# A change to a kernel

A Trainium2 kernel in raw Bass. Each change is traced through the code before it is run; then its result is given, and at the end why.

## The inputs

The reference program's inputs, by name, type and shape:

~~~text
L0_attn_hidden_states: float32 [4, 1024, 256]
L0_attn_Wq: float32 [256, 256]
L0_attn_bq: float32 [256]
L0_attn_Wk: float32 [256, 256]
L0_attn_bk: float32 [256]
L0_attn_Wv: float32 [256, 256]
L0_attn_bv: float32 [256]
L0_attn_Wo: float32 [256, 256]
L0_attn_bo: float32 [256]
L0_attn_emb_rel_k: float32 [1, 9, 16]
L0_attn_emb_rel_v: float32 [1, 9, 16]
L0_ffn_gate_w: float32 [256, 8]
L0_ffn_gate_b: float32 [8]
L0_ffn_w1: float32 [8, 256, 1024]
L0_ffn_w3: float32 [8, 256, 1024]
L0_ffn_w2: float32 [8, 1024, 256]
~~~

## The kernel

This version passes the check below. Parts that the changes do not touch are left out, as marked.

~~~python
import concourse.bass as bass
from concourse import mybir
from contextlib import ExitStack
F32 = mybir.dt.float32
BF16 = mybir.dt.bfloat16
F16 = mybir.dt.float16
ALU = mybir.AluOpType
ACT = mybir.ActivationFunctionType
AX = mybir.AxisListType
P = 128
NB, L, E = 4, 1024, 256
H, D = 16, 16
T = NB * L
NT = T // P
TB = L // P
KC = E // P
CH = 512
NC = T // CH
CT = CH // P
W = 4
# ... lines 21 to 29 left out
SIDE = P // 2
# ... lines 31 to 38 left out
TS = 2 * P
XE = E + 4
NS = 2 * T // TS + X - 1
# ... lines 42 to 45 left out
ST = TS // P
# ... lines 47 to 51 left out
def scratch(nc):
    def dram(name, shape, dt):
        return nc.dram_tensor(name, shape, dt, kind="Internal").ap()
    return dict(
        xn=dram("xn_rows", [T + ST * P, E], F32),
# ... lines 57 to 61 left out
        slots=dram("slot_table", [NS * TS, 4], F32),
        moe=dram("expert_sums", [T + ST * P, E], F32),
    )
def held_over(nc, ctx, stacks):
    def sb(name, shape, dt=F32):
        return ctx.enter_context(nc.sbuf_tensor(name, shape, dt))
    def sem(name):
        return ctx.enter_context(nc.semaphore(name))
# ... lines 70 to 74 left out
    rows = sb("rows", [P, 2, CT, XE])
    spare_rows = rows[:, 1].rearrange("p i e -> p (i e)")
    tab = spare_rows[:, 0:4 * NS * ST].rearrange("p (n f) -> p n f", f=4)
    cols = [spare_rows[:, (4 + i) * NS * ST:(5 + i) * NS * ST] for i in range(3)]
    ws = big[:, 0:2 * KC * F].rearrange("p (m k f) -> p m k f", m=2, k=KC)
    return dict(
        wo=big[:, 2 * KC * F:].rearrange("p (k e) -> p k e", k=KC), bob=spare_rows[:, 7 * NS * ST:7 * NS * ST + E],
        rv=spare_rows[:, 7 * NS * ST + E:7 * NS * ST + E + D], c_in=sem("c_in"),
        tab=tab, token=cols[0].bitcast(mybir.dt.int32), mine=cols[1], gate=cols[2],
        tab_in=sems("tab_in"), token_ok=sem("token_ok"),
        w2s=w2s, area=area, w_in=sems("w_in"),
        kw=big[:].rearrange("p (u e) -> p u e", u=2), ws=ws, rows=rows,
        xr=rows[:, 0].rearrange("p (u i) e -> p u i e", u=2),
# ... lines 88 to 90 left out
        up=sb("up", [P, 2, NS]), down=sb("down", [P, 2, NS]),
# ... lines 92 to 101 left out
def stores_out(nc, ctx, held):
    def sem(name):
        return ctx.enter_context(nc.semaphore(name))
    return dict(
        part=[held["area"][:, i].bitcast(F16).rearrange("p (a t) -> p a t", a=2 * KC) for i in range(PARTS)],
        vrow=held["area"][:, 2].rearrange("p (i e) -> p i e", i=CT), rows=held["rows"],
        st_xn=sem("st_xn"), st_rows=sem("st_rows"), st_v=sem("st_v"), st_pad=sem("st_pad"),
        st_part=[sem(f"st_part{i}") for i in range(PARTS)])
def load_stack(eng, dr, stacks, g, u, row, came):
    for dst, src, parts in ((stacks["qs"], dr["sq"], Q_PARTS), (stacks["ks"], dr["sk"], K_PARTS)):
# ... lines 112 to 114 left out
def gather_rows(nc, dr, xr, token, came, s, u):
    for i in range(ST):
        nc.gpsimd.indirect_dma_start(
            out=xr[:, u, i, 0:E], out_offset=None, in_=dr["xn"],
            in_offset=bass.IndirectOffsetOnAxis(ap=token[:, s * ST + i:s * ST + i + 1], axis=0)).then_inc(came[u], 16)
def load_window(eng, dr, t, qw, kw, came):
    q_v = dr["q"].rearrange("(n p) e -> n p e", p=P)
    k_v = dr["k"][0:T, :].rearrange("(n p) e -> n p e", p=P)
    eng.dma_start(qw, q_v[t]).then_inc(came, 16)
    eng.dma_start(kw, bass.AP(k_v[t].tensor, k_v[t].offset, [[E, P], [1, NM * E]])).then_inc(came, 16)
def norm_and_project(nc, c, dr, x, Wq, bq, Wk, bk, Wv, bv, rel_k, gate_w, gate_b, band, logits, size, w1, w3, wsum, stacks, stores, held):
    with ExitStack() as ctx:
# ... lines 127 to 130 left out
        def sem(name):
            return ctx.enter_context(nc.semaphore("a_" + name))
# ... lines 133 to 158 left out
        qrow, krow = (stores["rows"][:, i, :, 0:E] for i in range(2))
# ... lines 160 to 192 left out
        with nc.Block() as block:
            @block.sync
            def _(sp):
# ... lines 196 to 198 left out
                for i, src in enumerate((bq, bk)):
                    sp.dma_start(bcol[:, i, :], src.rearrange("(k p) -> p k", p=P),
                                 allow_slow_non_contiguous=True).then_inc(w_in, 16)
                    sp.dma_start(brow[:, i, :], src.rearrange("(o e) -> o e", o=1).broadcast_to([P, E])).then_inc(w_in, 16)
                sp.dma_start(bvb[:], bv.rearrange("(o e) -> o e", o=1).broadcast_to([P, E])).then_inc(w_in, 16)
# ... lines 204 to 207 left out
                sp.dma_start(gb[:], gate_b.rearrange("(o e) -> o e", o=1).broadcast_to([P, X])).then_inc(w_in, 16)
                sp.wait_ge(const_ok, 1)
                for a in (dr["k"], dr["v"]):
                    for r in (0, W + T):
                        sp.dma_start(a[r:r + W, :], zpad[:]).then_inc(st_pad, 16)
                rows_xn = dr["xn"][0:T].rearrange("(n i p) e -> n p i e", p=P, i=CT)
# ... lines 214 to 218 left out
                def put_part(n, b, u, p):
                    sp.wait_ge(part_ok[p], n + 1)
                    for a, parts in enumerate((dr["sq"], dr["sk"])):
                        for k in range(KC):
                            rows = parts[p, b, 2 * k:2 * k + 2, :, :, u * CH:(u + 1) * CH].rearrange("g h d c -> (g h d) c")
                            sp.dma_start(rows, part[p][:, a * KC + k, :]).then_inc(st_part[p], 16)
                def chunk(n, u, b):
                    if n == EARLY - 1:
                        for p in range(PARTS):
                            sp.wait_ge(st_part[p], 16 * 2 * KC * 2)
                        load_stack(sp, dr, stacks, 0, 0, 0, stacks["in1"])
# ... lines 230 to 232 left out
                    sp.dma_start(rows_view(dr["v"], W)[n], vrow).then_inc(st_v, 16)
                    sp.wait_ge(krow_ok, n + 1)
                    sp.dma_start(rows_view(dr["q"])[n], qrow).then_inc(st_rows, 16)
                    sp.dma_start(rows_view(dr["k"], W)[n], krow).then_inc(st_rows, 16)
# ... lines 237 to 246 left out
            def _(pool):
# ... lines 248 to 261 left out
                nc.gpsimd.tensor_tensor(rk[:], relk[:].rearrange("p (m o) -> p m o", o=1).broadcast_to([P, NM, 8]),
                                        hmask[:].rearrange("p (o h) -> p o h", o=1).broadcast_to([P, NM, 8]),
                                        ALU.mult).then_inc(const_ok, 1)
            @block.vector
            def _(dve):
                def normed(n):
# ... lines 268 to 275 left out
                    nc.vector.tensor_tensor(mv[:, 0, :], st[:, :, 1], st[:, :, 4], ALU.add)
                    nc.vector.tensor_tensor(mv[:, 1, :], st[:, :, 1], st[:, :, 4], ALU.subtract)
                    link(nc.vector.tensor_tensor(mv[:, 2, :], st[:, :, 2], st[:, :, 5], ALU.add), 2)
                    nc.vector.tensor_scalar(mv[:, 0, :], mv[:, 0, :], 0.5, None, ALU.mult)
                    nc.vector.tensor_scalar(mv[:, 2, :], mv[:, 2, :], 1.0 / E, EPS, ALU.mult, ALU.add)
                    link(nc.vector.scalar_tensor_tensor(out=mv[:, 1, :], in0=mv[:, 1, :], scalar=0.25, in1=mv[:, 1, :],
                                                        op0=ALU.mult, op1=ALU.mult), 3)
                    nc.vector.tensor_tensor(std[:], mv[:, 1, :], mv[:, 2, :], ALU.add).then_inc(var_ok, 1)
# ... lines 284 to 291 left out
                def values(n):
                    dve.wait_ge(v_ok, n + 1)
                    after(dve, st_v, 16 * n)
                    for u in range(2):
                        src = pv[:, u, :].rearrange("p (i e) -> p i e", i=2)
                        b = bvb[:].rearrange("p (o e) -> p o e", o=1).broadcast_to([P, 2, E])
                        last = nc.vector.tensor_tensor(vrow[:, 2 * u:2 * u + 2, :], src, b, ALU.add)
                    last.then_inc(v_out, 1)
                def relative(n):
                    dve.wait_ge(rel_ok, n + 1)
                    for i in range(CT):
                        o = (i % 2) * RG
                        nc.vector.tensor_tensor(logits[:, n * CT + i, :], pv[:, i // 2, o + RELW:o + RG], gb[:], ALU.add)
                        src = pv[:, i // 2, o:o + RELW].rearrange("p (c m h) -> p c m h", c=2, m=NM)
                        for k in range(KC):
                            last = nc.vector.tensor_tensor(
                                band[:, n * CT + i, :, k * 8:(k + 1) * 8], src[:, k, :, :],
                                c["edge"][:, n * CT + i, :].rearrange("p (m o) -> p m o", o=1).broadcast_to([P, NM, 8]),
                                ALU.add)
                    last.then_inc(rel_out, 1)
                def first_maximum(n, j):
                    k = early_turn(n, j)
                    if k is not None:
# ... lines 315 to 317 left out
                        nc.vector.tensor_tensor_reduce(
                            out=seen[:], in0=ph[:], in1=c["hide"][:, at:at + CH], scale=1.0, scalar=LOW,
                            op0=ALU.add, op1=ALU.max, accum_out=first_most[:, half, h, row:row + 1]).then_inc(first_ok, 1)
                def chunk(n, u, b):
# ... lines 322 to 331 left out
                    for a in range(2):
                        rows = slice(a * KC, (a + 1) * KC)
                        last = nc.vector.scalar_tensor_tensor(out=part[1][:, rows, :], in0=qkT[:, rows, :], scalar=size[:, a:a + 1],
                                                              in1=part[0][:, rows, :], op0=ALU.mult, op1=ALU.subtract)
# ... lines 336 to 339 left out
                def sizes():
                    steps = [0]
                    def then(ins):
                        steps[0] += 1
                        ins.then_inc(size_ok, 1)
                        dve.wait_ge(size_ok, steps[0])
                    dve.wait_ge(square_ok, 2)
                    dve.wait_ge(norm_ok, 1)
                    then(nc.vector.scalar_tensor_tensor(out=bound[:], in0=pv[:, 0, :].rearrange("p (a e) -> p a e", a=2),
                                                        scalar=float(E), in1=bound[:], op0=ALU.mult, op1=ALU.add))
# ... lines 350 to 352 left out
                    then(nc.vector.scalar_tensor_tensor(out=most[:, 3:4], in0=most[:, 1:2], scalar=2.0, in1=most[:, 2:3],
                                                        op0=ALU.mult, op1=ALU.add))
# ... lines 355 to 362 left out
                    nc.vector.tensor_scalar(size[:, 2:3], size[:, 2:3], float(D) ** -0.5, None, ALU.mult).then_inc(most_ok, 1)
# ... lines 364 to 368 left out
            def _(act):
# ... lines 370 to 375 left out
                def chunk(n, u, b):
# ... lines 377 to 391 left out
                    for a in range(2):
                        rows = slice(a * KC, (a + 1) * KC)
                        last = nc.scalar.activation(part[0][:, rows, :], qkT[:, rows, :], ACT.Copy, scale=size[:, a:a + 1])
# ... lines 395 to 509 left out
class Route:
    def __init__(self, nc, ctx, logits, dst, meta, spare, table, iota_e, slot_expert):
        def sb(name, shape, dt=F32):
            return ctx.enter_context(nc.sbuf_tensor("r_" + name, shape, dt))
        def sem(name):
            return ctx.enter_context(nc.semaphore("r_" + name))
        I32 = mybir.dt.int32
        self.nc, self.logits, self.dst, self.meta, self.spare = nc, logits, dst, meta, spare
        self.table, self.iota_e, self.slot_expert = table, iota_e, slot_expert
        self.iota_k = sb("iota_k", [P, T // TS])
        self.iota_s = sb("iota_s", [P, NS])
        self.iota_i = sb("iota_i", [P, NS], I32)
# ... lines 522 to 527 left out
        self.first = sb("first", [P, 2, NT])
# ... lines 529 to 535 left out
        self.over = sb("over", [P, X, T // TS])
        self.slots = sb("slots", [P, X])
# ... lines 538 to 541 left out
        self.where = sb("where", [P, 2, NT])
        self.past = sb("past", [P, NS, X])
# ... lines 544 to 547 left out
    def constants(self, pool):
        nc = self.nc
        count = [0]
        def then(ins):
            count[0] += 1
            ins.then_inc(self.made, 1)
            pool.wait_ge(self.made, count[0])
        then(nc.gpsimd.iota(self.iota_i[:], [[1, NS]], base=0, channel_multiplier=0))
        then(nc.gpsimd.memset(self.tri[:], 1.0))
        then(nc.gpsimd.memset(self.ones[:], 1.0))
        then(nc.gpsimd.affine_select(out=self.tri[:], in_=self.tri[:], compare_op=ALU.is_gt, fill=0.0, base=0,
                                     pattern=[[1, P]], channel_multiplier=-1))
# ... lines 560 to 563 left out
        then(nc.gpsimd.tensor_copy(self.spare[:], self.iota_t[:, NT:NT + 1]))
# ... lines 565 to 576 left out
    def choose(self, dve):
        nc = self.nc
        iota_e, first, hot, rest, scan, ends = self.iota_e, self.first, self.hot, self.rest, self.scan, self.ends
        place, meta, eg, m, slot_expert = self.place, self.meta, self.eg, self.m, self.slot_expert
        def then(ins):
            self.steps += 1
            ins.then_inc(self.chain, 1)
            dve.wait_ge(self.chain, self.steps)
        def over_x(a):
            return a.rearrange("p (n o) -> p n o", o=1).broadcast_to([P, NT, X])
        def over_n(a):
            return a.rearrange("p (o e) -> p o e", o=1).broadcast_to([P, NT, X])
        dve.wait_ge(self.made, self.CONST)
        then(nc.vector.tensor_scalar(self.iota_k[:], self.iota_i[:, 0:T // TS], float(TS), None, ALU.mult))
        for k, src in ((0, self.logits), (1, rest)):
            then(nc.vector.tensor_reduce(m[:, k, :], src[:], AX.X, ALU.max))
            then(nc.vector.tensor_tensor(self.eq, src[:], over_x(m[:, k, :]), ALU.is_equal))
            then(nc.vector.scalar_tensor_tensor(out=self.cand, in0=self.eq, scalar=-float(X), in1=over_n(iota_e[:]),
                                                op0=ALU.mult, op1=ALU.add))
            then(nc.vector.tensor_reduce(first[:, k, :], self.cand, AX.X, ALU.min))
            then(nc.vector.tensor_scalar_add(first[:, k, :], first[:, k, :], float(X)))
            then(nc.vector.tensor_tensor(hot[:, k], over_n(iota_e[:]), over_x(first[:, k, :]), ALU.is_equal))
            if k == 0:
                then(nc.vector.scalar_tensor_tensor(out=rest[:], in0=hot[:, 0], scalar=FAR, in1=self.logits[:],
                                                    op0=ALU.mult, op1=ALU.add))
        nc.vector.tensor_tensor(self.chosen[:], hot[:, 0], hot[:, 1], ALU.add).then_inc(self.chosen_ok, 1)
        nc.vector.tensor_tensor(self.gap[:], m[:, 1, :], m[:, 0, :], ALU.subtract).then_inc(self.gap_ok, 1)
    def settle(self, dve):
        nc = self.nc
        iota_e, first, hot, rest, scan, ends = self.iota_e, self.first, self.hot, self.rest, self.scan, self.ends
        place, meta, eg, m, slot_expert = self.place, self.meta, self.eg, self.m, self.slot_expert
        def then(ins):
            self.steps += 1
            ins.then_inc(self.chain, 1)
        def over_x(a):
            return a.rearrange("p (n o) -> p n o", o=1).broadcast_to([P, NT, X])
        def over_n(a):
            return a.rearrange("p (o e) -> p o e", o=1).broadcast_to([P, NT, X])
        KMAX = T // TS
        dve.wait_ge(self.eg_ok, 1)
        then(nc.vector.tensor_scalar_add(self.sg[:], eg[:], 1.0))
        yield
        then(nc.vector.tensor_copy(meta[:, :, 3], first[:, 0, :]))
        yield
        then(nc.vector.reciprocal(rest[:, :, 0], self.sg[:]))
        yield
        then(nc.vector.tensor_tensor(meta[:, :, 1], eg[:], rest[:, :, 0], ALU.mult))
        yield
        then(nc.vector.tensor_tensor(meta[:, :, 2], rest[:, :, 0], meta[:, :, 1], ALU.subtract))
        yield
        dve.wait_ge(self.count_ok, 1)
        total = self.counts[:, 1]
        then(nc.vector.tensor_copy(scan[:, 0], total))
        yield
        a, step = 0, 1
        while step < NT:
            then(nc.vector.tensor_copy(scan[:, 1 - a, 0:step, :], scan[:, a, 0:step, :]))
            yield
            then(nc.vector.tensor_tensor(scan[:, 1 - a, step:, :], scan[:, a, step:, :], scan[:, a, 0:NT - step, :], ALU.add))
            yield
            a, step = 1 - a, 2 * step
        then(nc.vector.tensor_tensor(self.over[:], scan[:, a, NT - 1, :].rearrange("p (e o) -> p e o", o=1).broadcast_to([P, X, KMAX]),
                                     self.iota_k[:].rearrange("p (o k) -> p o k", o=1).broadcast_to([P, X, KMAX]), ALU.is_gt))
        yield
        then(nc.vector.tensor_reduce(self.slots[:], self.over[:], AX.X, ALU.add))
        yield
        then(nc.vector.tensor_copy(ends[:, 0, :], self.slots[:]))
        yield
        b, step = 0, 1
        while step < X:
            then(nc.vector.tensor_copy(ends[:, 1 - b, 0:step], ends[:, b, 0:step]))
            yield
            then(nc.vector.tensor_tensor(ends[:, 1 - b, step:], ends[:, b, step:], ends[:, b, 0:X - step], ALU.add))
            yield
            b, step = 1 - b, 2 * step
        then(nc.vector.tensor_tensor(self.start[:], ends[:, b, :], self.slots[:], ALU.subtract))
        yield
        then(nc.vector.tensor_scalar(self.start[:], self.start[:], float(TS), None, ALU.mult))
        yield
        then(nc.vector.tensor_tensor(place[:], scan[:, a], total, ALU.subtract))
        yield
        then(nc.vector.tensor_tensor(place[:], place[:], self.counts[:, 0], ALU.add))
        yield
        then(nc.vector.tensor_tensor(place[:], place[:], over_n(self.start[:]), ALU.add))
        yield
        for k in range(2):
            then(nc.vector.tensor_tensor(self.pick[:, k], hot[:, k], place[:], ALU.mult))
            yield
            then(nc.vector.tensor_reduce(self.where[:, k, :], self.pick[:, k], AX.X, ALU.add))
            yield
        then(nc.vector.tensor_tensor(self.past[:], self.iota_s[:].rearrange("p (s o) -> p s o", o=1).broadcast_to([P, NS, X]),
                                     ends[:, b, :].rearrange("p (o e) -> p o e", o=1).broadcast_to([P, NS, X]), ALU.is_ge))
        yield
        then(nc.vector.tensor_reduce(slot_expert[:], self.past[:], AX.X, ALU.add))
        yield
        then(nc.vector.tensor_scalar_min(slot_expert[:], slot_expert[:], float(X - 1)))
# ... lines 673 to 678 stand in the diff
    X1 = TB * HG
    FOLDS = 4
    MLEAD = 9
    AHEAD = 46
    LEADS = [AHEAD - XS] + [min(12 + 2 * (g - 1), 20) for g in range(1, NG)]
    TURN0, TURN1 = 22, 59
    HALF = X1 // 2
    FIRST_ROWS = 2 * MROWS * HG
    COUNT_AT, SETTLE_AT = 1, 2
    NEAR_AT, BATCH = 4, 3
    B1, B2, BP = 2, 3, 4
    SUMS = 5
    SPREAD_AT = 26
    N_SUMS = -(-(NT + ST) // SUMS)
    with ExitStack() as ctx:
        def sb(name, shape, dt=F32):
            return ctx.enter_context(nc.sbuf_tensor("t_" + name, shape, dt))
        def ps(name, shape, dt=F32):
            return ctx.enter_context(nc.psum_tensor("t_" + name, shape, dt))
        def sem(name):
            return ctx.enter_context(nc.semaphore("t_" + name))
        def sems(name):
            return [sem(f"{name}{i}") for i in range(2)]
        qs, ks, in1, in2 = stacks["qs"], stacks["ks"], stacks["in1"], stacks["in2"]
        lows, highs = slice(0, ROWS), slice(SIDE, STACK + ROWS)
        vx = sb("vx", [P, 2, TB, HG * VW])
        vv = held["area"][:, 0].rearrange("p (u i v) -> p u i v", u=2, v=HG * D)
        pr = sb("pr", [P, BP, HG, CH])
        mx = sb("mx", [P, HG, TB])
        seen = held["area"][:, 3].bitcast(BF16).rearrange("p (u l) -> p u l", u=2)
        mparts = sb("mparts", [P, 4, HG, TB], F16)
        mt = sb("mt", [2 * HG * TB, P], F16)
        ot = sb("ot", [P, CH])
        zero = sb("zero", [P, ST, XE])
        tab, token, tab_in, token_ok = (held[n] for n in ("tab", "token", "tab_in", "token_ok"))
        CHUNK = 8 * ST
        qw = stores["vrow"][:, 0:2, :]
# ... lines 716 to 722 stand in the diff
        s1 = ps("s1", [P, B1, L])
        s2 = ps("s2", [P, B2, CH])
        po = ps("po", [P, CH])
        vin, pad_ok, vx_ok = sems("vin"), sem("pad_ok"), sem("vx_ok")
        zeros_ok, both_ok = sem("zeros_ok"), sem("both_ok")
        s1_ok, mx_ok, chain, mparts_ok, mt_ps_ok, mt_ok, m_in = (
            sem("s1_ok"), sem("mx_ok"), sem("chain"), sem("mparts_ok"), sem("mt_ps_ok"), sem("mt_ok"), sem("m_in"))
        s2_ok, exp_ok, pv_ok, ot_ok, otT_ok, oa_ok = (
            sem("s2_ok"), sem("exp_ok"), sem("pv_ok"), sem("ot_ok"), sem("otT_ok"), sem("oa_ok"))
        N_STACK = 2 * ROWS // D
        ws, wh, wl, xr, xh, xl, up, down = (held[n] for n in ("ws", "wh", "wl", "xr", "xh", "xl", "up", "down"))
        x_in, ws_in, xt_ps, xt_ok, xl_ok, wh_ok, wl_ok = (
            held[n] for n in ("x_in", "ws_in", "xt_ps", "xt_ok", "xl_ok", "wh_ok", "wl_ok"))
        w2s, w_in = held["w2s"], held["w_in"]
        ones = sb("ones", [2 * X, P])
        diag = sb("diag", [2 * X, 2 * X])
        wmax = sb("wmax", [2 * X, 1])
        bound = sb("bound", [P, 2, X])
        slot_is = sb("slot_is", [P, NS, X])
        picked = sb("picked", [P, NS, X])
        slot_bound = sb("slot_bound", [P, 2, NS])
        ones_ok, wt_ok, wb_ok, setup, up_ok, near_ok = (
            sem("ones_ok"), sem("wt_ok"), sem("wb_ok"), sem("setup"), sem("up_ok"), sem("near_ok"))
        W_TURN, B_TURN, X_TURN = 6, 14, 24
        vd = dr["v"][W:W + T, :].rearrange("(b i p) (g v) -> b g p i v", p=P, i=TB, v=HG * D)
        def turn(u, n):
            return (u * XS + n) % B2
        def freed(g, u, n):
            return g * XS + n - 2 + (1 if u == 0 and n < 2 else 0)
        def value_turn(k):
            half, i = k // TB, k % TB
            return half * TB * HG + max(3 * i + 11, HG * (i + 1) + 2)
        def first_passed(g, n):
            if g == 0 and n < TURN0:
                return XS + LEADS[0] + -(-(2 - LEADS[0]) * (n + 1) // TURN0)
            if g == 0:
                return XS + 2 + min(-(-XS * (n + 1 - TURN0) // (TURN1 - TURN0)),
                                    XS + max(0, -(-(LEADS[1] - 2) * (n + 1 - TURN1) // (XS - TURN1))))
            more = LEADS[min(g + 1, NG - 1)]
            return min(NG * XS, XS * (g + 1) + LEADS[g] + -(-(XS + more - LEADS[g]) * (n + 1) // XS))
        def rows_turn(g):
            return XS - MLEAD if g else TURN1
        def rows_tile(g, half=1):
            if g == 0:
                return (first_passed(0, TURN0) + 1) // 2
            return (first_passed(g - 1, rows_turn(g - 1)) + 1) // 2
        def tile_of(n):
            return n // CT % HG, n // HALF * CT + n % CT
        def far_pieces(tile, half):
            pieces = []
            for r in range(2):
                first = tile * P + r * SIDE - W
                a, b = max(first, half * CH), min(first + SIDE + 2 * W, half * CH + CH)
                if a < b:
                    pieces.append((r, a - half * CH, b - a, a - (tile * P - W)))
            return pieces
        route = Route(nc, ctx, logits, dst, meta, spare, table, iota_e, slot_expert)
        with nc.Block() as block:
            @block.sync
            def _(sp):
                def load1(g, u):
                    load_stack(sp, dr, stacks, g, u, 0, in1)
                def load_values(b, gg, u):
                    sp.dma_start(vv[:, u], vd[b, gg]).then_inc(vin[u], 16)
                def load2(g, b, gg, u):
                    load_values(b, gg, u)
                    load_stack(sp, dr, stacks, g, u, STACK, in2)
                def half_maximum(u, half):
                    sp.wait_ge(mt_ok, half + 1)
                    for j in range(MROWS):
                        for h in range(HG):
                            row = (j * HG + h) * TB + half * CT
                            sp.dma_start(qs[SIDE + j:SIDE + j + 1, u, h, half * CH:(half + 1) * CH].rearrange("o (i t) -> o i t", t=P),
                                         mt[row:row + CT, :]).then_inc(m_in, 16)
                def maximum(g, u):
                    sp.wait_ge(mt_ok, g + 2)
# ... lines 799 to 805 stand in the diff
                for p in range(PARTS):
                    sp.wait_ge(stores["st_part"][p], 16 * 2 * KC * NC)
                load_values(0, 0, 0)
                half_maximum(0, 0)
                load2(1, 0, 1, 1)
                def step(g, b2, g2, u, more1=True, more2=True):
                    maximum(g + 1, 1 - u)
                    if more1:
                        sp.wait_ge(s1_ok, X1 * (g + 2) - HALF)
                        load1(g + 3, 1 - u)
                    if more2:
                        sp.wait_ge(pv_ok, 2 * TB * (g + 1))
                        load2(g + 2, b2, g2, u)
                sp.wait_ge(s1_ok, X1 - HALF)
                load1(2, 0)
# ... lines 821 to 828 stand in the diff
                for r in range(NB - 2):
                    for v in range(4):
                        step(4 * r + 2 + v, r + 1, v, v % 2)
                        piece = slice((4 * r + v) * SUMS, min((4 * r + v + 1) * SUMS, NT + ST))
                        if piece.start < NT + ST:
                            sp.dma_start(sums[:, piece], zero[:, 0:1, 0:E].broadcast_to(
                                [P, piece.stop - piece.start, E])).then_inc(sums_out, 16)
                step(10, 3, 0, 0)
                step(11, 3, 1, 1)
                step(12, 3, 2, 0)
                step(13, 3, 3, 1, more1=False)
                step(14, 0, 0, 0, more1=False, more2=False)
                sp.wait_ge(sums_out, 16 * N_SUMS)
                def expert(s):
                    return sp.value_load(table[0:1, s:s + 1], min_val=0, max_val=X - 1)
                def load_split(s, m):
                    sp.dma_start(ws[:, m], (w1, w3)[m][expert(s)].rearrange("(k p) f -> p k f", p=P)).then_inc(ws_in[m], 16)
                def load_second(s):
                    sp.dma_start(w2s[:, s], w2[expert(s)].rearrange("(k p) f -> p k f", p=P)).then_inc(w_in[s], 16)
                sp.wait_ge(band_ok, NT)
# ... lines 849 to 855 stand in the diff
                sp.wait_ge(vx_ok, NG)
                load_second(0)
                load_second(1)
                c_in, rv = held["c_in"], held["rv"]
                sp.dma_start(held["wo"], Wo.rearrange("(k p) e -> p k e", p=P)).then_inc(c_in, 16)
                sp.dma_start(held["bob"], bo.rearrange("(o e) -> o e", o=1).broadcast_to([P, E])).then_inc(c_in, 16)
                for m in range(NM):
                    r = m * (H // 2)
                    sp.dma_start(rv[r:r + H // 2, :], rel_v[0, m:m + 1, :].broadcast_to([H // 2, D])).then_inc(c_in, 16)
                for m in range(2):
                    sp.wait_ge(wl_ok, NPC * (m + 1))
                    load_split(1, m)
            @block.gpsimd
            def _(pool):
                nc.gpsimd.memset(vx[:], 0.0).then_inc(pad_ok, 1)
                pool.wait_ge(pad_ok, 1)
                nc.gpsimd.memset(vx[:].rearrange("p u i (h v) -> p (u i h) v", v=VW)[:, :, D:D + 1], 1.0).then_inc(pad_ok, 1)
                route.constants(pool)
                nc.gpsimd.memset(zero[:], 0.0).then_inc(zero_ok, 1)
                pool.wait_ge(zero_ok, 1)
                nc.gpsimd.tensor_copy(zero[:, 0, E:E + 1], spare[:])
                nc.gpsimd.tensor_scalar(zero[:, 1, E:E + 1], spare[:], float(P), None, ALU.add).then_inc(zero_ok, 1)
                def products(t, u, k):
                    pool.wait_ge(win_in[u], 32 * (k + 1))
                    held = kw[:, u, :].rearrange("p (m e) -> p m e", m=NM)
                    nc.gpsimd.tensor_tensor(held, held, qw[:, u:u + 1, :].broadcast_to([P, NM, E]), ALU.mult).then_inc(mul_ok, 1)
                def fold(t, u):
                    terms = kw[:, u, :].rearrange("p (q d) -> p q d", d=D)
                    pool.wait_ge(mul_ok, t + 1)
                    for f in range(FOLDS):
                        w = D >> (f + 1)
                        if f < FOLDS - 1:
                            nc.gpsimd.tensor_tensor(terms[:, :, 0:w], terms[:, :, 0:w], terms[:, :, w:2 * w],
                                                    ALU.add).then_inc(fold_ok, 1)
                            pool.wait_ge(fold_ok, (FOLDS - 1) * t + f + 1)
                        else:
                            nc.gpsimd.tensor_tensor(dot[:, u, :].rearrange("p (q o) -> p q o", o=1), terms[:, :, 0:w],
                                                    terms[:, :, w:2 * w], ALU.add).then_inc(sum_ok, 1)
                    pool.wait_ge(sum_ok, t + 1)
                def add_to_band(t, u):
                    scores = band[:, t, :, :].rearrange("p m h -> p (m h)")
                    nc.gpsimd.tensor_tensor(scores, scores, dot[:, u, :], ALU.add).then_inc(band_ok, 1)
# ... lines 898 to 909 stand in the diff
                pool.wait_ge(route.dst_ok, 1)
                for t in range(NT):
                    if t % BATCH == 0:
                        pool.wait_ge(mparts_ok, NEAR_AT + 2 + t // BATCH)
                    products(t, t % 2, t // 2)
                    fold(t, t % 2)
                    if t < NT - 2:
                        load_window(pool, dr, t + 2, qw[:, t % 2, :], kw[:, t % 2, :], win_in[t % 2])
                    add_to_band(t, t % 2)
                    if t % BATCH == BATCH - 1 or t == NT - 1:
                        for r in range(t // BATCH * BATCH, t + 1):
                            send(r)
                for i, part in enumerate((slice(0, CHUNK), slice(CHUNK, NS * ST))):
                    pool.wait_ge(tab_in[i], 16)
                    nc.gpsimd.tensor_copy(token[:, part], tab[:, part, 0]).then_inc(token_ok, 1)
                    pool.wait_ge(token_ok, i + 1)
                    if i == 0:
                        for n in range(2):
                            gather_rows(nc, dr, xr, token, x_in, n, n)
                nc.gpsimd.memset(ones[:], 1.0).then_inc(ones_ok, 1)
                pool.wait_ge(up_ok, 1)
                pool.wait_ge(pv_ok, 2 * TB * (NG - 1))
                for n in range(2 * NPC):
                    m, k, cols = n // NPC, n % NPC // 2, slice(n % 2 * (F // 2), (n % 2 + 1) * (F // 2))
                    pool.wait_ge(ws_in[m], 16)
                    nc.gpsimd.tensor_scalar(wh[:, 0, m, k, cols], ws[:, m, k, cols], up[:, m, 0:1], None, ALU.mult).then_inc(wh_ok, 1)
            @block.tensor
            def _(pe):
                def pass1(at):
                    tile, half = at // 2, at % 2
                    g, u, buf = tile // X1, tile // X1 % 2, tile % B1
                    h, i = tile_of(tile % X1)
                    if half == 0:
                        if tile % X1 == 0 or tile == HALF:
                            pe.wait_ge(in1[u], 16 * N_STACK * (g // 2 + 1))
                        for behind in (g - 1, g):
                            if behind >= 0 and tile == rows_tile(behind):
                                pe.wait_ge(mt_ok, behind + 2)
                        after(pe, mx_ok, tile - B1 + 1 - HALF)
                    last = nc.tensor.matmul(s1[:, buf, half * CH:(half + 1) * CH], qs[lows, u, h, i * P:(i + 1) * P],
                                            ks[lows, u, h, half * CH:(half + 1) * CH], start=True, stop=True, tile_position=(0, 0))
                    if half == 1:
                        last.then_inc(s1_ok, 1)
                def pass2(g, u, n):
                    half, i, h, bank = n // (TB * HG), n // HG % TB, n % HG, turn(u, n)
                    after(pe, exp_ok, freed(g, u, n))
                    far = far_pieces(i, half)
                    last = nc.tensor.matmul(s2[:, bank, :], ks[highs, u, h, i * P:(i + 1) * P],
                                            qs[highs, u, h, half * CH:(half + 1) * CH],
                                            start=True, stop=not far, tile_position=(SIDE, 0))
                    for x, (r, a, m, j) in enumerate(far):
                        last = nc.tensor.matmul(s2[:, bank, a:a + m], c["eye"][SIDE:P, r, :], c["far"][SIDE:P, r, j:j + m],
                                                start=False, stop=(x == len(far) - 1), tile_position=(SIDE, 0))
                    last.then_inc(s2_ok, 1)
                def values(g, u, k, part):
                    half, i = k // TB, k % TB
                    cols = slice(part * (CH // 2), (part + 1) * (CH // 2))
                    if part == 0:
# ... lines 968 to 995 left out
                def first_slot(n):
# ... lines 997 to 1005 left out
                    if n == X_TURN:
                        pe.wait_ge(x_in[0], 16 * ST)
                        for j in range(KC):
                            for i in range(ST):
# ... lines 1010 to 1054 left out
            def _(dve):
# ... lines 1056 to 1058 left out
                def maxima(b, v):
                    g, u = NG // NB * b + v, v % 2
                    def parts(s, before):
# ... lines 1062 to 1067 left out
                        nc.vector.tensor_tensor(neg_v[:, b, v, :, s], mparts[:, 0, :, s], mparts[:, 1, :, s], ALU.add).then_inc(mparts_ok, 1)
# ... lines 1069 to 1073 left out
                    for n in range(0 if g else HALF, X1):
# ... lines 1075 to 1077 left out
                        nc.vector.tensor_tensor_reduce(
                            out=seen[:, buf, :], in0=s1[:, buf, :], in1=c["hide"][:, (TB - 1 - row) * P:(TB - 1 - row) * P + L],
                            scale=1.0, scalar=LOW, op0=ALU.add, op1=ALU.max, accum_out=mx[:, h, row:row + 1]).then_inc(mx_ok, 1)
# ... lines 1081 to 1097 left out
                def then(ins):
                    steps[0] += 1
                    ins.then_inc(tail_ok, 1)
                    dve.wait_ge(tail_ok, steps[0])
                def set_up():
                    done = [0]
                    def then(ins):
                        done[0] += 1
                        ins.then_inc(setup, 1)
                        dve.wait_ge(setup, done[0])
# ... lines 1108 to 1110 left out
                    then(nc.vector.tensor_tensor(slot_is[:], iota_e[:].rearrange("p (o e) -> p o e", o=1).broadcast_to([P, NS, X]),
                                                 slot_expert[:].rearrange("p (s o) -> p s o", o=1).broadcast_to([P, NS, X]),
# ... lines 1113 to 1115 left out
                    for m in range(2):
                        then(nc.vector.tensor_tensor(picked[:], slot_is[:],
                                                     bound[:, m:m + 1, :].broadcast_to([P, NS, X]), ALU.mult))
                        then(nc.vector.tensor_reduce(slot_bound[:, m, :], picked[:], AX.X, ALU.add))
# ... lines 1120 to 1123 left out
                def take_share(tiles, heads):
                    rows = oa[:, tiles, heads, :]
                    share = neg[:, tiles, heads].rearrange("p n (h o) -> p n h o", o=1)
                    nc.vector.tensor_tensor(rows, rows, share.broadcast_to(list(rows.shape)), ALU.mult)
# ... lines 1128 to 1135 left out
                nc.vector.tensor_tensor(band[:], band[:], bmax[:].rearrange("p n (o h) -> p n o h", o=1).broadcast_to(
                    [P, NT, NM, H]), ALU.add).then_inc(near_ok, 1)
# ... lines 1138 to 1229 left out
def finish_and_experts(nc, c, dr, held, x, Wo, bo, rel_v, band, oa, w1, w3, w2, table, slot_expert, out):
    with ExitStack() as ctx:
# ... lines 1232 to 1235 left out
        def sem(name):
            return ctx.enter_context(nc.semaphore("e_" + name))
# ... lines 1238 to 1243 left out
        tab, token, mine, gate, tab_in, token_ok = (held[n] for n in ("tab", "token", "mine", "gate", "tab_in", "token_ok"))
        sg = sb("sg", [P, 2, TS])
        hT = sb("hT", [P, FC, TS])
        y = sb("y", [P, 2, ST, E])
        px = ps("px", [P, KC, TS])
        pa = ps("pa", [P, PA, 2, TS])
        py = ps("py", [P, ST, CH])
# ... lines 1251 to 1257 left out
        R = NM * HH
# ... lines 1259 to 1275 left out
        on = sb("on", [P, 2, E])
# ... lines 1277 to 1288 left out
        sums_v, out_v = (a.rearrange("(n p i) e -> n p (i e)", p=P, i=CT) for a in (dr["moe"][0:T, :], out))
        def windows(n):
            v = dr["v"][0:T, :].rearrange("(n p) e -> n p e", p=P)[n]
            return bass.AP(v.tensor, v.offset, [[E, P], [1, NM * E]])
        def slots(eng, body):
            for s in range(NS):
# ... lines 1295 to 1301 left out
        with nc.Block() as block:
            @block.sync
            def _(sp):
# ... lines 1305 to 1311 left out
                def slot(s, u, k, tiles=True):
                    if not isinstance(s, int) or 0 < s < NS - 1:
                        sp.wait_ge(y_ps, s)
                        load(s + 1, 1 - u)
                    if not isinstance(s, int) or s < NS - 2:
                        load_split(s + 2, 0)
                        load_split(s + 2, 1)
                slots(sp, slot)
                sp.wait_ge(r_out, 16 * NT)
                sp.wait_ge(y_out[0], 32 * ((NS + 1) // 2))
                sp.wait_ge(y_out[1], 32 * (NS // 2))
# ... lines 1323 to 1326 left out
            def _(pool):
                def put(s, u, k):
# ... lines 1329 to 1332 left out
                    for i in range(ST):
                        nc.gpsimd.indirect_dma_start(
                            out=dr["moe"], out_offset=bass.IndirectOffsetOnAxis(ap=token[:, s * ST + i:s * ST + i + 1], axis=0),
                            in_=y[:, u, i, :], in_offset=None, compute_op=ALU.add).then_inc(y_out[u], 16)
                def add_rows(t, u, k):
                    pool.wait_ge(res_ok, t + 1)
                    pool.wait_ge(y_out[u], 32 * (k + 1))
                    nc.gpsimd.indirect_dma_start(
                        out=dr["moe"], out_offset=bass.IndirectOffsetOnAxis(ap=rows_at[:, t:t + 1], axis=0),
                        in_=res[:, u, :], in_offset=None, compute_op=ALU.add).then_inc(r_out, 16)
# ... lines 1343 to 1345 left out
                def products(t, u, k):
                    pool.wait_ge(v_in[u], 32 * (k + 1))
                    after(pool, res_ok, t - 1)
                    nc.gpsimd.tensor_tensor(xb[:, u, :], xt[:, u, :], bob, ALU.add)
                    after(pool, on_ok, t - 1)
                    for k in range(2):
                        cols = slice(k * P, (k + 1) * P)
                        nc.gpsimd.tensor_tensor(
                            prod[:, u, :, cols].rearrange("p m (h d) -> p m h d", d=D),
                            vs[:, u, :, cols].rearrange("p m (h d) -> p m h d", d=D),
                            e[:, u, k * R:(k + 1) * R].rearrange("p (m h o) -> p m h o", h=HH, o=1).broadcast_to([P, NM, HH, D]),
# ... lines 1357 to 1360 left out
                def slot(s, u, k, tiles=True):
                    tiles = tiles and not (isinstance(s, int) and s >= TSLOTS)
                    if 0 < s < NS - 1:
                        pool.wait_ge(xt_ps, s)
                        gather_rows(nc, dr, xr, token, x_in, s + 1, 1 - u)
# ... lines 1366 to 1381 left out
                for s in range(NS):
                    slot(s, s % 2, s // 2, tiles=s < TSLOTS)
                put(NS - 1, (NS - 1) % 2, (NS - 1) // 2)
                pool.wait_ge(y_out[0], 32 * ((NS + 1) // 2))
                pool.wait_ge(y_out[1], 32 * (NS // 2))
            @block.tensor
            def _(pe):
                def columns(s, u, k):
                    pe.wait_ge(x_in[u], 16 * ST * (k + 1))
                    after(pe, xl_ok, s)
                    for j in range(KC):
                        for i in range(ST):
# ... lines 1394 to 1404 left out
                def outputs(s, u, f):
# ... lines 1406 to 1408 left out
                    for i in range(ST):
# ... lines 1410 to 1442 left out
                def slot(s, u, k, tiles=True):
                    first, final = isinstance(s, int) and s == 0, isinstance(s, int) and s == NS - 1
                    pe.wait_ge(xl_ok, s + 1)
                    pe.wait_ge(wl_ok, 2 * NPC * (s + 1))
                    for f in range(FC):
# ... lines 1448 to 1452 left out
                        elif not first:
# ... lines 1454 to 1461 left out
                slots(pe, slot)
            @block.scalar
            def _(act):
# ... lines 1465 to 1474 left out
                def keep_outputs(s, u, k):
# ... lines 1476 to 1478 left out
                    for i in range(ST):
                        last = nc.scalar.activation(y[:, u, i], py[:, i, 0:E], ACT.Copy, scale=gate[:, s * ST + i:s * ST + i + 1])
# ... lines 1481 to 1491 left out
                def slot(s, u, k, tiles=True):
                    first, final = isinstance(s, int) and s == 0, isinstance(s, int) and s == NS - 1
                    for f in range(FC):
# ... lines 1495 to 1503 left out
                        if f == LAG - 1 and not first:
# ... lines 1505 to 1510 left out
                slots(act, slot)
            @block.vector
            def _(dve):
# ... lines 1514 to 1518 left out
                def totals(t, j):
                    dve.wait_ge(e_ok, t + 1)
                    link(nc.vector.tensor_reduce(es[:].rearrange("p (k h) -> p k h", k=2), e[:, j, :].rearrange("p (k m h) -> p k h m", k=2, h=HH),
                                             AX.X, ALU.add))
                    linked(t, 1)
                    link(nc.vector.tensor_tensor(z[:], es[:], oa[:, t, :, D], ALU.add))
                    linked(t, 2)
                    link(nc.vector.reciprocal(rz[:], z[:]))
                def window_sum(t, j, part):
                    dve.wait_ge(prod_ok, 2 * t + part + 1)
                    cols = slice(part * P, (part + 1) * P)
                    link(nc.vector.tensor_reduce(o1[:, cols], prod[:, j, :, cols].rearrange("p m e -> p e m"), AX.X, ALU.add))
                def rows(t, j):
                    linked(t, 5)
                    link(nc.vector.tensor_tensor(o2[:].rearrange("p (h d) -> p h d", d=D), o1[:].rearrange("p (h d) -> p h d", d=D),
                                                 oa[:, t, :, 0:D], ALU.add))
# ... lines 1535 to 1537 left out
                    link(nc.vector.tensor_tensor(o3[:], o2[:], prow[:, 0, :], ALU.add))
                    linked(t, 7)
                    after(dve, on_ps_ok, t - 1)
                    nc.vector.tensor_tensor(on[:, j, :].rearrange("p (h d) -> p h d", d=D),
                                            o3[:].rearrange("p (h d) -> p h d", d=D),
                                            rz[:].rearrange("p (h o) -> p h o", o=1).broadcast_to([P, H, D]),
                                            ALU.mult).then_inc(on_ok, 1)
                def result(t, j):
                    dve.wait_ge(att_ok, t + 1)
                    after(dve, r_out, 16 * (t - 1))
                    nc.vector.tensor_tensor(res[:, j, :], prow[:, 1, :], xb[:, j, :], ALU.add).then_inc(res_ok, 1)
# ... lines 1549 to 1558 left out
                def gates():
                    for i in range(2):
                        dve.wait_ge(tab_in[i], 16)
                    nc.vector.tensor_tensor(
                        mine.rearrange("p (s i) -> p s i", i=ST), tab[:, :, 3].rearrange("p (s i) -> p s i", i=ST),
                        slot_expert[:].rearrange("p (s o) -> p s o", o=1).broadcast_to([P, NS, ST]), ALU.is_equal).then_inc(row_ok, 1)
                    dve.wait_ge(row_ok, 1)
                    nc.vector.tensor_tensor(mine, mine, tab[:, :, 2], ALU.mult).then_inc(row_ok, 1)
                    dve.wait_ge(row_ok, 2)
                    nc.vector.tensor_tensor(gate, mine, tab[:, :, 1], ALU.add).then_inc(gate_ok, 1)
                def relative_rows():
                    dve.wait_ge(set_ok, 2)
                    nc.vector.tensor_reduce(hsel[:], pick[:], AX.X, ALU.add).then_inc(rvm_ok, 1)
                    dve.wait_ge(rvm_ok, 1)
                    dve.wait_ge(c_in, 16 * (2 + NM))
                    last = nc.vector.tensor_tensor(
                        rvm[:], rv[0:R, :].rearrange("p (o d) -> p o d", o=1).broadcast_to([R, HH, D]),
                        hsel[0:R, :].rearrange("p (h o) -> p h o", o=1).broadcast_to([R, HH, D]), ALU.mult)
                    last.then_inc(rvm_ok, 1)
                def slot(s, u, k, tiles=True):
                    first, final = isinstance(s, int) and s == 0, isinstance(s, int) and s == NS - 1
                    for f in range(FC):
                        if f == 2 and first:
                            gates()
                        if f == 4 and first:
# ... lines 1584 to 1592 left out
                        stages(s, u, f, tiles, {
                            3: [(result, 1), (totals, 0)], 4: [(lambda t, j: window_sum(t, j, 0), 0)],
                            5: [(lambda t, j: window_sum(t, j, 1), 0)], 7: [(rows, 0)]})
                slots(dve, slot)
def constants(nc, c):
    with ExitStack() as ctx:
        made = ctx.enter_context(nc.semaphore("const_made"))
        with nc.Block() as block:
            @block.gpsimd
            def _(pool):
                count = [0]
                def then(ins):
                    count[0] += 1
                    ins.then_inc(made, 1)
                    pool.wait_ge(made, count[0])
# ... lines 1608 to 1625 left out
                first = c["edge"][:].rearrange("p (b i) m -> p b i m", i=TB)[:, :, 0, :]
                final = c["edge"][:].rearrange("p (b i) m -> p b i m", i=TB)[:, :, TB - 1, :]
                then(nc.gpsimd.affine_select(out=first, in_=first, compare_op=ALU.is_ge, fill=FAR, base=-W,
# ... lines 1629 to 1631 left out
def build(nc, x, Wq, bq, Wk, bk, Wv, bv, Wo, bo, rel_k, rel_v, gate_w, gate_b, w1, w3, w2, out, stages=9):
    with ExitStack() as ctx:
# ... lines 1634 to 1639 left out
        dr = scratch(nc)
# ... lines 1641 to 1644 left out
        spare = sb("spare", [P, 1])
        size = sb("size", [P, 3])
        table = sb("table", [1, NS], mybir.dt.int32)
        slot_expert = sb("slot_expert", [P, NS])
# ... lines 1649 to 1652 left out
        with ExitStack() as early:
# ... lines 1654 to 1662 left out
            norm_and_project(nc, c, dr, x, Wq, bq, Wk, bk, Wv, bv, rel_k, gate_w, gate_b, band, logits, size, w1, w3, wsum, stacks, stores, held)
            if stages < 2: return
            if stages == 2: return
            attention(nc, c, dr, stacks, stores, held, band, bmax, neg, oa, logits, dst, meta, spare, table, iota_e, slot_expert, wsum, w1, w3, w2, Wo, bo, rel_v)
            if stages < 4: return
        finish_and_experts(nc, c, dr, held, x, Wo, bo, rel_v, band, oa, w1, w3, w2, table, slot_expert, out)
# ... lines 1669 to 1685 left out
~~~

## The check

Each version is built for the chip and then run in the instruction-level simulator with its race detector on. The run must end, and the outputs must be finite and agree with the reference within bounds. A version can fail by a data race, a semaphore race, a deadlock, NaN or inf, wrong values, a read of memory that it has not written, or a refusal by the build. The simulator fills memory that was never written with NaN and refuses most reads of bytes that still belong to an earlier tile.

## Change 1, to the kernel above

~~~diff
--- before.py
+++ after.py
@@ -673,6 +673,18 @@
         yield
         then(nc.vector.tensor_copy(self.table[:], slot_expert[0:1, :]))
         yield
+        tile, rows = self.first, NS * ST
+        then(nc.vector.tensor_scalar(tile[:], self.where[:], (1 - P) / 2, 1.0 / P, ALU.add, ALU.mult))
+        yield
+        then(nc.vector.tensor_scalar(tile[:], tile[:], 2.0 ** 23, None, ALU.add))
+        yield
+        then(nc.vector.tensor_scalar(tile[:], tile[:], -2.0 ** 23, None, ALU.add))
+        yield
+        then(nc.vector.tensor_scalar(self.where[:], self.where[:], float(rows), None, ALU.mult))
+        yield
+        then(nc.vector.scalar_tensor_tensor(out=self.where[:], in0=tile[:], scalar=1.0 - P * rows, in1=self.where[:],
+                                            op0=ALU.mult, op1=ALU.add))
+        yield
         nc.vector.tensor_copy(self.dst[:], self.where[:].rearrange("p k n -> p n k")).then_inc(self.dst_ok, 1)
 def attention(nc, c, dr, stacks, stores, held, band, bmax, neg, oa, logits, dst, meta, spare, table, iota_e, slot_expert, wsum, w1, w3, w2, Wo, bo, rel_v):
     XS = 2 * TB * HG
@@ -716,7 +728,7 @@
         kw = held["kw"]
         dot = sb("dot", [P, 2, NM * H])
         sent, zero_ok, zero_out = sem("sent"), sem("zero_ok"), sem("zero_out")
-        sums_out = sem("sums_out")
+        sums_out, empty_ok = sem("sums_out"), sem("empty_ok")
         win_in = sems("win_in")
         mul_ok, sum_ok, band_ok, fold_ok = sem("mul_ok"), sem("sum_ok"), sem("band_ok"), sem("fold_ok")
         tail_ok, share_ok = sem("tail_ok"), sem("share_ok")
@@ -799,7 +811,7 @@
                     for j in range(MROWS):
                         sp.dma_start(qs[SIDE + j:SIDE + j + 1, u].rearrange("o h (i t) -> o (h i) t", t=P),
                                      mt[j * X1:(j + 1) * X1, :]).then_inc(m_in, 16)
-                zeros = dr["slots"].rearrange("(r i p) f -> i p r f", p=P, i=ST)
+                slots_v = dr["slots"].rearrange("(p n) f -> p n f", p=P)
                 load_stack(sp, dr, stacks, 0, 0, STACK, in2)
                 load_stack(sp, dr, stacks, 1, 1, 0, in1)
                 sp.wait_ge(stores["st_v"], 16 * NC)
@@ -821,8 +833,8 @@
                 half_maximum(0, 1)
                 step(0, 0, 2, 0)
                 sp.wait_ge(zero_ok, 2)
-                for i in range(ST):
-                    sp.dma_start(zeros[i], zero[:, i:i + 1, E:XE].broadcast_to([P, NS, XE - E])).then_inc(zero_out, 16)
+                sp.wait_ge(empty_ok, 3)
+                sp.dma_start(slots_v, tab).then_inc(zero_out, 16)
                 sp.dma_start(dr["xn"][T:T + ST * P].rearrange("(i p) e -> p i e", p=P), zero[:, :, 0:E]).then_inc(zero_out, 16)
                 step(1, 0, 3, 1)
                 sums = dr["moe"].rearrange("(n p) e -> p n e", p=P)
@@ -849,7 +861,6 @@
                 load_split(0, 0)
                 load_split(0, 1)
                 sp.wait_ge(sent, 32 * NT)
-                slots_v = dr["slots"].rearrange("(n p) f -> p n f", p=P)
                 for i, part in enumerate((slice(0, CHUNK), slice(CHUNK, NS * ST))):
                     sp.dma_start(tab[:, part], slots_v[:, part]).then_inc(tab_in[i], 16)
                 sp.wait_ge(mx_ok, NG * X1 - HALF)
@@ -898,12 +909,17 @@
                     pool.wait_ge(band_ok, t + 1)
                 def send(t):
                     if t == 0:
-                        pool.wait_ge(zero_out, 16 * (ST + 1))
+                        pool.wait_ge(zero_out, 32)
                     for k in range(2):
                         nc.gpsimd.indirect_dma_start(
                             out=dr["slots"], out_offset=bass.IndirectOffsetOnAxis(ap=dst[:, t, k:k + 1], axis=0),
                             in_=meta[:, t, :], in_offset=None).then_inc(sent, 16)
                 pool.wait_ge(stores["st_rows"], 32 * NC)
+                nc.gpsimd.memset(tab, 0.0).then_inc(empty_ok, 1)
+                pool.wait_ge(empty_ok, 1)
+                empty = tab.rearrange("p (s i) f -> p s i f", i=ST)
+                for i in range(ST):
+                    nc.gpsimd.tensor_scalar(empty[:, :, i, 0], spare[:].broadcast_to([P, NS]), float(P * i), None, ALU.add).then_inc(empty_ok, 1)
                 pool.wait_ge(stores["st_v"], 16 * NC)
                 for t in range(2):
                     load_window(pool, dr, t, qw[:, t, :], kw[:, t, :], win_in[t])
~~~

### Trace

1. The hunks in order.
 - `settle`: five new VectorE steps before the `dst` copy. They use `self.first` as `tile`, rewrite `self.where`, and take `rows = NS * ST`.
 - Semaphores: new `empty_ok`.
 - SP: the view `zeros` is replaced by `slots_v = "(p n) f -> p n f"`, defined earlier.
 - SP after `step(0, ...)`: the ST fill DMAs from `zero` become one DMA from `tab`, behind `sp.wait_ge(empty_ok, 3)`.
 - SP later: the old `slots_v` (`"(n p) f"`) is removed, so the load of `tab` uses the new view.
 - Pool `send`: the wait becomes `zero_out` 32.
 - Pool after the `st_rows` wait: a memset of `tab` and ST `tensor_scalar` writes of column 0.

2. The intended index. `tab[p, n]` used to be DRAM row n*128 + p and is now row p*rows + n. For a position w = 128n + p, the new row is (w - 128n)*rows + n = w*rows + n*(1 - 128*rows). The last two new steps compute `where*rows`, then `tile*(1.0 - P*rows) + where`. The formula is right if `tile` is exactly n.

3. Sizes. TS = 256, ST = 2, T = 4096 and NT = 32, so NS = 32 + X - 1 and rows = 2*NS. With X = 8, taken for illustration, NS = 39, rows = 78 and the table has 9984 rows. Then w*rows stays below 9984*78 = 778752, and all of these are exact in fp32. Precision of the products is no concern.

4. Who reads `self.first` after it is overwritten? `meta[:, :, 3]` was copied from `first[:, 0, :]` early in `settle`, and `hot` was formed in `choose`. The printed lines hold no later read. `tile` and `where` are both [P, 2, NT]. The helper `then` here only increments `chain`. The wait between yields belongs to the driver of the generator, which is left out, and so is the way it spreads the steps over turns.

5. Is `tile` exactly n? The first step gives (w - 63.5)/128 = n + p/128 - 0.49609375.
 - Middle trip, w = 300: n = 2, p = 44, value 1.84765625. Adding 2^23 gives 8388609.84765625. The spacing in [2^23, 2^24) is 1, so it rounds to 8388610, and subtracting gives 2. Correct.
 - Last position of a tile, w = 255: value 1.49609375 rounds to 1. Correct.
 - w = 128: value 0.50390625, and 2^23 + 0.504 rounds to 2^23 + 1, giving 1. Correct.
 - w = 127: value 0.49609375 rounds to 0. Correct.

6. First position, w = 0: the value is -0.49609375. The sum 8388608 - 0.49609375 lies below 2^23, where fp32 spacing is 0.5. Its neighbours are 8388607.5 and 8388608, and the nearer is 8388607.5. The intermediate is stored in an F32 tile by one instruction, and the next subtracts 2^23, so `tile` = -0.5 and not 0.
 How far does this reach? The value falls below -0.25 for p/128 < 0.24609375, hence p <= 31. At w = 31 it is -0.25390625, giving -0.5. At w = 32 it is -0.24609375, which rounds to 0. All of w = 0..31 get -0.5. For n >= 1 the sum is above 2^23, so nothing else is hit.

7. Would computing both operands at higher precision rescue it? The Trainium skill's page "VectorE: DVE Perf Modes" gives VectorE compute as fp32 internal. Even a wider sum would be rounded to fp32 at the write of `tile`, to the same 8388607.5.

8. Are positions 0..31 used? `place` is the inclusive scan minus `total`, plus `counts[:, 0]`, plus `start`. The triangle is made with `compare_op=ALU.is_gt` over `[[1, P]]` with multiplier -1, which is strict, so ranks start at 0. `start` is `ends - slots` times TS, hence 0 for the first expert with tokens. With 8192 choices spread over the experts, that expert ordinarily has at least 32 rows. At the least, rank 0 always exists, so w = 0 is always hit.

9. What destination do they get? New row = w*rows - 0.5*(1 - 128*rows) = (64 + w)*rows - 0.5. For w = 0 and rows = 78 this is 4991.5 where 0 was meant. The final `tensor_copy` into `dst` converts it to an integer, and the Trainium skill does not say how VectorE rounds there.
 - Rounded to even, it is 4992 = 64*78, which is `tab[64, 0]`. That row belongs to w = 64, so two sends write one row and one is lost.
 - Truncated, it is 4991, `tab[63, 77]`, a row of the last slot, whose expert is `slot_expert[NS-1]`.
 In neither case does the row reach `tab[0, 0]`. That cell keeps the fill value, a spare token with zero gates.

10. Effect on the output. Either one row of the pair is lost, or the token goes through the last slot's expert with `gate = mine*... + tab[:, :, 1]`. Up to 32 tokens lose or change the contribution of the first non-empty expert. All values stay finite, because spare rows of `xn` are zeroed and destinations lie inside the table (at most 95*78 = 7410).

11. Fill through `tab`. `tab` lies in `rows[:, 1]`, which `krow` used as a store source. Pool waits `st_rows` 32*NC, both stores of all NC chunks, before `memset(tab, 0.0)`. Then `pool.wait_ge(empty_ok, 1)` orders the memset before the two `tensor_scalar`s, which write disjoint columns. `spare` is written in `route.constants` behind its `then` wait. Total `empty_ok` = 1 + 2 = 3, which matches SP's wait. Contents are [spare + 128i, 0, 0, 0], as `zero[:, i, E:XE]` gave. This closes.

12. Semaphore `zero_out`. One fill plus one `xn` pad is 16 + 16 = 32, equal to the new wait. Both must land for 32, so partial counts cannot pass it. Is the later load into `tab` ordered after the fill has read it? SP waits `sent` 32*NT, and Pool sends only after `zero_out` 32. Closed.

13. Deadlock. Pool's new work depends only on `st_rows`, issued in the earlier block. SP's wait on `empty_ok` comes after `step(0, ...)`, which Pool's new lines do not wait for. No cycle appears.

14. Could the collision count as a race first? Only under the rounding to even, if the first non-empty expert has 65 or more rows, and if the detector follows indirect rows. The printed sends already go to `dr["slots"]` without waits between them. This is possible, but less certain than the misplacement, which occurs under every rounding.

15. Weighing. The synchronisation of the new fill closes at `wait_ge(empty_ok, 3)` and `wait_ge(zero_out, 32)`. The rounding constant 2^23 fails for negative fractions, so positions 0..31 receive tile -0.5 and are sent to wrong table rows. The forecast is finite wrong outputs for the tokens in those positions, with a reported write collision in DRAM as the lesser possibility.

Verdict before the run: it gives wrong values (chance of passing: 5 in 100).

### Result

The version failed with a data race.

~~~text
RaceCondition: Single-core race (core 0)
WRITE(slot_table) without proper synchronization with prior op WRITE(slot_table) that updates t_sent to 32, but this WRITE only waited on t_sent >= 0. Both are SDMA packets (numbered per (queue, engine) ring, over the whole run, in the order their producers registered them): prior is packet #11 on SWDGE queue 0 (qPoolDynamic) engine 2; current is packet #12 on SWDGE queue 0 (qPoolDynamic) engine 6: different SDMA engines of one queue, and nothing but a waited semaphore orders packets across engines. Remedy: wait the earlier DMA's semaphore before issuing the later one, or keep every packet of  [cut]
Prior Instruction I-2119 :  PL DMACopy out=[dt.float32@slot_table_set:[[4, 9984], [1, 4]]] in=[dt.float32@meta_set:[[128, 128], [1, 4]], dt.int32@dst_set+1:[[64, 128], [1, 1]], R[Pool_last_index_2117]] queue=qPoolDynamic mode=Copy oob_is_err=True cce_op=AluOpType.bypass single_packet=False ant_dge_precooked=False  update:S[t_sent]+=16
Current Instruction I-2122 :  PL DMACopy out=[dt.float32@slot_table_set:[[4, 9984], [1, 4]]] in=[dt.float32@meta_set+4:[[128, 128], [1, 4]], dt.int32@dst_set+2:[[64, 128], [1, 1]], R[Pool_last_index_2120]] queue=qPoolDynamic mode=Copy oob_is_err=True cce_op=AluOpType.bypass single_packet=False ant_dge_precooked=False  update:S[t_sent]+=16
~~~

## Trying a fix

Steps 6, 9 and 14 found it. The cut message names `slot_table` writes from `dst_set+1` (t=0, k=1) and `dst_set+2` (t=1, k=0), with `t_sent` unwaited; 9984 confirms rows = 78. A larger constant must keep the sums above 2^23, making rows distinct.

~~~diff
--- before.py
+++ after.py
@@ -677,7 +677,7 @@
         then(nc.vector.tensor_scalar(tile[:], self.where[:], (1 - P) / 2, 1.0 / P, ALU.add, ALU.mult))
         yield
-        then(nc.vector.tensor_scalar(tile[:], tile[:], 2.0 ** 23, None, ALU.add))
-        yield
-        then(nc.vector.tensor_scalar(tile[:], tile[:], -2.0 ** 23, None, ALU.add))
+        then(nc.vector.tensor_scalar(tile[:], tile[:], 3.0 * 2.0 ** 22, None, ALU.add))
+        yield
+        then(nc.vector.tensor_scalar(tile[:], tile[:], -3.0 * 2.0 ** 22, None, ALU.add))
         yield
         then(nc.vector.tensor_scalar(self.where[:], self.where[:], float(rows), None, ALU.mult))
~~~

12582912 plus any value from -0.49609375 to below 78 stays inside [2^23, 2^24), where spacing is 1. No value is a tie, so `tile` is exactly n, and w = 0 gives row 0. The map from position to row is then one to one, so sends no longer overlap. No count, space or step changes. The remaining risk is a fault in left-out lines, such as the driver of `settle`, that the race hid. Chance of passing: 90 in 100.

The patched version passed the check.

The pass confirms that the larger constant gives distinct rows and leaves the outputs within the bounds; no chip run was made. It does not show how the copy into `dst` rounds, since every index is now whole. The patch cures the fault and keeps the new layout and the fill through `tab`. It adds no wait and gives up nothing. The printed code shows no other place to mend.

## Why change 1 failed

The deciding rule is that the engine or queue gives no order between two writes of one DRAM row by separate DMAs. The Trainium skill's "DMA: Bandwidth & Descriptors" states it. Before the change the sends were just as unwaited, and distinct rows protected them.

Of the two roundings in step 9, the race points to the upward one: (64 + w)*78 - 0.5 becomes exactly the row of position w + 64. This is an inference, and it does not tell ties to even from ties upward. The exact positions are not named.

A chip would be harmed: the intended cell keeps its filler, and if the chip rounds as the simulator does, one row of each pair is lost. No chip run shows this.

The trace in hindsight. Steps 6 and 9 found the arithmetic; steps 14 and 15 drew the wrong verdict from it. Step 14 called the race "possible, but less certain than the misplacement", and step 15 ranked it below wrong outputs. A comparison of outputs comes only after the run has ended, so a collision in the sends is met first.

Two doubts were left unchecked. Whether the checker follows indirect rows was partly answerable: all sends write `dr["slots"]` with no `sent` wait between them and the earlier kernel passed, so it cannot treat each as a write of the whole table. It either follows the rows or ignores such writes, and the pass with distinct rows, after the race, bears out the first. Whether 65 positions exist in the first non-empty expert was also near: 8192 choices over 8 experts average 1024. The rounding mode was open as well, and step 9 rightly kept both cases.

Step 3's illustrative X = 8 is borne out by the result. Step 14's "Only under the rounding to even" is too narrow: rounding ties upward gives the same row, so it would collide too. The closures of steps 11 to 13 hold: the patched version passes with those lines.

To carry over. When computed indices feed unwaited indirect writes, check that they stay distinct at the smallest position too, and count a collision as a race met before any comparison. Rounding by adding 2^23 can fail for a negative fraction, here for every value below -0.25, because the sum drops to where fp32 spacing is 0.5.
